# A change to a kernel

A Trainium2 kernel in raw Bass. Each change is traced through the code before it is run; then its result is given, and at the end why.

## The inputs

From the reference program:

~~~python
kernel_name = 'mk_adj_preln_d4_adj_r2_8f47ef'
~~~

The reference program's inputs, by name, type and shape:

~~~text
x: float32 [16, 512, 128]
adj: float32 [512, 512]
L0_gnn_W1: float32 [256, 128]
L0_gnn_b1: float32 [256]
L0_gnn_g1: float32 [256]
L0_gnn_be1: float32 [256]
L0_gnn_W2: float32 [128, 256]
L0_gnn_b2: float32 [128]
L0_gnn_g2: float32 [128]
L0_gnn_be2: float32 [128]
L1_gnn_Wg0: float32 [128, 128]
L1_gnn_bg0: float32 [128]
L1_gnn_Wg1: float32 [128, 128]
L1_gnn_bg1: float32 [128]
L1_gnn_Wih: float32 [4, 512, 128]
L1_gnn_Whh: float32 [4, 512, 128]
L1_gnn_bih: float32 [4, 512]
L1_gnn_bhh: float32 [4, 512]
L2_gnn_alpha_train: float32 [512]
L2_gnn_w: float32 [128, 128]
L2_gnn_d: float32 [128]
L2_gnn_fc_in_w: float32 [128, 128]
L2_gnn_fc_in_b: float32 [128]
L3_gnn_W1: float32 [128, 256]
L3_gnn_W2: float32 [256, 512]
L3_gnn_W3: float32 [512, 128]
~~~

## The kernel

This version passes the check below. Parts that the changes do not touch are left out, as marked.

~~~python
import numpy as np
def graph_stack_kernel(nc, d):
    import concourse.bass as bass
    from concourse import mybir
    from concourse.alu_op_type import AluOpType as ALU
    from contextlib import ExitStack, contextmanager
    from math import comb
    ACT = mybir.ActivationFunctionType
    AX = mybir.AxisListType
    f32, f32r = mybir.dt.float32, mybir.dt.float32r
    P, B, NT, D = d["x"].shape
    N = NT * P
    C1 = d["L0_W1T"].shape[1] // P
# ... lines 14 to 21 left out
    QUADS = B // 4
# ... lines 23 to 26 left out
    rows = {}
    at = 0
    for name, n in (("bih", 4 * SKIPS), ("bhh", 4 * SKIPS), ("b1", C1), ("g1", C1), ("be1", C1), ("b2", 1),
                    ("g2", 1), ("be2", 1), ("bg1", 1), ("alpha", NT), ("d", 1), ("fcb", 1)):
        rows[name] = (at, n)
        at += n
    NVEC = at
    assert d["vectors"].shape == (P, NVEC)
    def as_f32(ap):
        return ap.bitcast(f32)
# ... lines 37 to 40 left out
    with ExitStack() as top:
        def sb(ctx, name, shape, dt=f32, side=None):
            return ctx.enter_context(nc.sbuf_tensor(name, shape, dt, side=side))
# ... lines 44 to 47 left out
        def sem(ctx, name):
            in_stage.append(nc.alloc_semaphore(name=name, num=windows[0][len(in_stage)]))
            return in_stage[-1]
        @contextmanager
        def stage():
            with ExitStack() as ctx:
                yield ctx
            nc.clear_and_free_semaphores(in_stage)
            in_stage.clear()
            windows.append(windows.pop(0))
        bank = [top.enter_context(nc.psum_tensor(f"bank{i}", [P, 512], f32)) for i in range(8)]
# ... lines 59 to 62 left out
        vec = sb(top, "vec", [P, NVEC])
        lstm_bias = sb(top, "lstm_bias", [P, 4 * SKIPS])
        eps_col = sb(top, "eps_col", [P, 1])
# ... lines 66 to 75 left out
        HN = [sb2(top, f"HN{s}", [P, NT, D]) for s in range(2)]
        def col(name, i=0):
            a, n = rows[name]
            return vec[:, a + i:a + i + 1]
# ... lines 80 to 83 left out
        def wait_apart(eng, semaphore, value):
            eng.wait_ge(semaphore, value)
            for engine, passed in s_passed:
                if engine is eng:
                    eng.sem_inc(passed, 1)
        class LN:
            def __init__(self, ctx, tag, by=None):
                self.by = by
                self.steps = 2 if by is None else 3
                self.stats_ready = sem(ctx, tag + "_ln_stats_ready")
                self.mv_ready = sem(ctx, tag + "_ln_mv_ready")
                self.std_ready = sem(ctx, tag + "_ln_std_ready")
                self.rstd_ready = sem(ctx, tag + "_ln_rstd_ready")
                self.xn_ready = [sem(ctx, f"{tag}_ln_xn_ready_{s}") for s in range(2)]
                self.hi_ready = [sem(ctx, f"{tag}_ln_hi_ready_{s}") for s in range(2)]
                self.ready = [sem(ctx, f"{tag}_ln_ready_{s}") for s in range(2)]
        def ln_stats(dve, ln, q, of=None):
# ... lines 101 to 110 left out
        def ln_std(act, ln, q):
            act.wait_ge(ln.mv_ready, q + 1)
            nc.scalar.activation(std[:], mv[:, :, :, 1], ACT.Sqrt, bias=eps_col[:]).then_inc(ln.std_ready, 1)
        def ln_rstd(dve, ln, q):
# ... lines 115 to 118 left out
            nc.vector.reciprocal(rstd[:], std[:]).then_inc(ln.rstd_ready, 1)
            dve.wait_ge(ln.rstd_ready, ln.steps * q + 1)
            if ln.by is not None:
                nc.vector.tensor_tensor(rstd[:], rstd[:], ln.by[:], ALU.mult).then_inc(ln.rstd_ready, 1)
                dve.wait_ge(ln.rstd_ready, ln.steps * q + 2)
            nc.vector.scalar_tensor_tensor(out=shift[:], in0=mv[:, :, :, 0], scalar=-1.0, in1=rstd[:],
                                           op0=ALU.mult, op1=ALU.mult).then_inc(ln.rstd_ready, 1)
        def ln_apply(act, ln, s, q, of=None):
            of = q if of is None else of
            act.wait_ge(ln.rstd_ready, ln.steps * q + ln.steps)
            wait_apart(act, ln.ready[s], q + 1)
            for t in range(NT):
                last = nc.scalar.activation(XN[s][:, t], X[:, bass.ds(2 * of + s, 1), t].rearrange("p a f -> p (a f)"), ACT.Relu,
                                            bias=shift[:, s, t:t + 1], scale=rstd[:, s, t:t + 1])
            last.then_inc(ln.xn_ready[s], 1)
        def ln_split(eng, ln, s, q, used=None, used_at=None):
# ... lines 135 to 137 left out
            eng.tensor_copy(HN[s][0][:], XN[s][:]).then_inc(ln.hi_ready[s], 1)
            eng.wait_ge(ln.hi_ready[s], q + 1)
            eng.tensor_tensor(HN[s][1][:], XN[s][:], as_f32(HN[s][0][:]), ALU.subtract).then_inc(ln.ready[s], 1)
# ... lines 141 to 144 left out
        def ln_first_stats(dve, ln):
            for s in range(2):
                dve.sem_inc(ln.ready[s], 1)
# ... lines 148 to 151 left out
        def ln_taken(eng, ln, applied=1):
# ... lines 153 to 158 left out
            for semaphore, n in counts:
                eng.sem_inc(semaphore, n)
        def ln_split_all(pool, ln, used, per=1):
# ... lines 162 to 173 left out
        def aggregate(out, h, matT):
            for m in range(NT):
                last = products(out, (h[0][:, m], h[1][:, m]), (matT[0][:, m], matT[1][:, m]), m == 0, m == NT - 1)
            return last
# ... lines 178 to 188 left out
        AT = sb2(l1, "AT", [P, NT, N])
        AT_raw = nc.alloc_sbuf_tensor_at("AT_raw", [P, NT, N], f32, offset=AT_at + 4 * NT * N)
        Pn = adj
        PT_first = nc.alloc_sbuf_tensor_at("P_transposed_first", [P, NT, N], f32, offset=AT_at)
# ... lines 193 to 198 left out
        W2T = sb(l0, "W2T", [P, C1, D])
        H1 = sb(l0, "H1", [P, C1, B, N])
        st1 = sb(l0, "st1", [P, C1, B, 6])
        st2 = sb(l0, "st2", [P, B, 6])
        alpha_all = sb(l0, "alpha_all", [P, N])
        bn = sb(l0, "bn", [P, C1 + 1, 2])
        bn_std = sb(l0, "bn_std", [P, C1 + 1])
        bn_rstd = sb(l0, "bn_rstd", [P, C1 + 1])
        bn_scale = sb(l0, "bn_scale", [P, C1 + 1])
        bn_shift = sb(l0, "bn_shift", [P, C1 + 1])
        l0a = l0.enter_context(ExitStack())
        AhT = sb2(l0a, "AhT", [P, NT, N])
        with stage() as c:
            AG = [sb2(c, f"AG{s}", [P, N]) for s in range(2)]
# ... lines 213 to 224 left out
            s_x = [sem(c, f"x_loaded_{k}") for k in range(QUADS + 1)]
# ... lines 226 to 258 left out
            block = c.enter_context(nc.Block())
            @block.sync
            def _(sp):
                def load_x(k, b, n):
                    sp.dma_start(X[:, b:b + n], d["x"][:, b:b + n]).then_inc(s_x[k], 16)
                for t in range(NT):
                    sp.dma_start(As[:, t], d["adj"][:, t]).then_inc(s_A[t], 16)
                load_x(0, 0, 2)
                load_x(1, 2, 2)
                sp.dma_start(alpha_all[:], d["L2_alpha"].partition_broadcast(P)).then_inc(s_al, 16)
                sp.dma_start(W2T[:], d["L0_W2T"]).then_inc(s_w, 16)
                sp.dma_start(wgn[:], d["L1_Wg"]).then_inc(s_w, 16)
                sp.dma_start(bg0_row[:], d["L1_bg0"]).then_inc(s_w, 16)
                for q in range(1, QUADS):
                    load_x(1 + q, 4 * q, 4)
                sp.dma_start(AT_raw[:], d["adjT"]).then_inc(s_adj, 16)
                sp.dma_start(adj[:], d["adj"]).then_inc(s_adj, 16)
                sp.dma_start(wih_raw[:], d["L1_WihT"]).then_inc(s_lw, 16)
                sp.dma_start(whh_raw[:], d["L1_WhhT"][:, 1:SKIPS]).then_inc(s_lw, 16)
                sp.dma_start(wT[:], d["L2_wT"]).then_inc(s_lw, 16)
                sp.dma_start(fc_n[:], d["L2_fc"]).then_inc(s_lw, 16)
                sp.wait_ge(s_lw, 64)
            @block.gpsimd
            def _(pool):
                nc.gpsimd.memset(ident[:], 0.0).then_inc(s_const, 1)
                nc.gpsimd.memset(ones[:], 1.0).then_inc(s_const, 1)
                nc.gpsimd.memset(eps_col[:], EPS).then_inc(s_const, 1)
# ... lines 286 to 290 left out
                def self_loops(t):
                    pool.wait_ge(s_off, t + 1)
                    pool.wait_ge(s_row, t + 1)
                    nc.gpsimd.tensor_tensor(diagonal_block(t), diagonal_block(t), ident[:], ALU.add).then_inc(s_loop, 1)
# ... lines 295 to 302 left out
                nc.gpsimd.tensor_tensor(W1T[1][:], w1n[:], as_f32(W1T[0][:]), ALU.subtract).then_inc(s_wlo, 1)
                half = slice(0, NT // 2)
                wait_apart(pool, ln.xn_ready[0], 1)
                nc.gpsimd.tensor_copy(HN[0][0][:, half], XN[0][:, half]).then_inc(s_half, 1)
                pool.wait_ge(s_half, 1)
                nc.gpsimd.tensor_tensor(HN[0][1][:, half], XN[0][:, half], as_f32(HN[0][0][:, half]), ALU.subtract).then_inc(s_half, 1)
                for t in range(NT):
                    nc.gpsimd.tensor_scalar(rowsum_diag[:, t], ident[:], rowsum[:, t:t + 1], None, ALU.mult).then_inc(s_rd, 1)
# ... lines 311 to 314 left out
                def alphas():
                    pool.wait_ge(s_sig, 2)
                    nc.gpsimd.tensor_scalar(alpha_half[:], alpha_half[:], 0.5 * DT, None, ALU.mult).then_inc(s_P, 1)
                    nc.gpsimd.tensor_scalar(alpha_all[:], alpha_all[:], 0.5 * DT, None, ALU.mult).then_inc(s_P, 1)
                    pool.wait_ge(s_P, 2)
                    nc.gpsimd.tensor_scalar(diag_col[:], alpha_half[:], -1.0, 1.0 - DT, ALU.mult, ALU.add).then_inc(s_P, 1)
                    pool.wait_ge(s_P, 3)
                    pool.wait_ge(s_bc, 1)
                    for t in range(NT):
                        nc.gpsimd.tensor_scalar(Pdiag[:, t], ident[:], diag_col[:, t:t + 1], None, ALU.mult).then_inc(s_P, 1)
                def P_rows(t):
                    if t == 0:
                        pool.wait_ge(s_adj, 32)
                    nc.gpsimd.tensor_scalar(Pn[:, t], adj[:, t], alpha_half[:, t:t + 1], None, ALU.mult).then_inc(s_P, 1)
                    nc.gpsimd.tensor_tensor(PT_first[:, t], AT_raw[:, t], alpha_all[:], ALU.mult).then_inc(s_P, 1)
# ... lines 330 to 347 left out
            def _(pe):
# ... lines 349 to 369 left out
                def agg(q, s):
                    pe.wait_ge(ln.ready[s], q + 2)
                    aggregate(bank[s][:], HN[s], AhT).then_inc(s_agg, 1)
                def pair(q, first, left):
                    for s in range(2):
                        b = 2 * q + s
                        pe.wait_ge(s_alo, b + 1)
                        for h in range(C1):
                            pe.wait_ge(s_h1, C1 * b + h + 1)
                            products(bank[2 + 2 * s + h][:], (W1T[0][:, h * P:(h + 1) * P], W1T[1][:, h * P:(h + 1) * P]),
                                     (AG[s][0][:], AG[s][1][:]), True, True).then_inc(s_w1, 1)
# ... lines 381 to 383 left out
                pe.wait_ge(ln.ready[0], 2)
                for m in range(NT):
                    pe.wait_ge(s_Ahlo, m + 1)
                    last = products(bank[0][:], (HN[0][0][:, m], HN[0][1][:, m]), (AhT[0][:, m], AhT[1][:, m]), m == 0, m == NT - 1)
# ... lines 388 to 397 left out
            @block.scalar
            def _(act):
                act.dma_start(w1n[:], d["L0_W1T"]).then_inc(s_w1n, 16)
                act.dma_start(vec[:], d["vectors"]).then_inc(s_vec, 16)
                act.wait_ge(s_const, 4)
                nc.scalar.activation(bn_std[:, 0:1], eps_col[:], ACT.Sqrt)
                act.wait_ge(s_w1n, 16)
                nc.scalar.activation(W1T[0][:], w1n[:], ACT.Copy).then_inc(s_whi, 1)
                act.wait_ge(s_deg, NT)
                nc.scalar.activation(dstd[:], deg[:], ACT.Sqrt).then_inc(s_dstd, 1)
                act.wait_ge(s_dinv, 1)
                for t in range(2, NT):
                    act.wait_ge(s_loop, t + 1)
                    nc.scalar.activation(As[:, t], As[:, t], ACT.Identity, scale=dinv[:, t:t + 1]).then_inc(s_rows, 1)
                def AhT_hi(u):
                    act.wait_ge(s_AhT, u + 1)
                    nc.scalar.activation(AhT[0][:, u], bank[u][:], ACT.Copy).then_inc(s_Ahhi, 1)
# ... lines 415 to 422 left out
                nc.scalar.activation(Wg0[:, 0], wgn[:, 0], ACT.Copy).then_inc(s_whi, 1)
                nc.scalar.activation(Wg1[0][:], wgn[:, 1], ACT.Copy).then_inc(s_whi, 1)
                act.wait_ge(s_vec, 16)
                a = rows["alpha"][0]
                nc.scalar.activation(alpha_half[:], vec[:, a:a + NT], ACT.Sigmoid).then_inc(s_sig, 1)
                act.wait_ge(s_al, 16)
                nc.scalar.activation(alpha_all[:], alpha_all[:], ACT.Sigmoid).then_inc(s_sig, 1)
                def agg_hi(q, s):
                    act.wait_ge(s_agg, 2 * q + s + 1)
                    nc.scalar.activation(AG[s][0][:], bank[s][:], ACT.Copy).then_inc(s_ahi, 1)
                def h1(q, s):
                    b = 2 * q + s
                    for h in range(C1):
                        wait_apart(act, s_w1, C1 * b + h + 1)
                        out = H1[:, h, bass.ds(b, 1)].rearrange("p a n -> p (a n)")
                        nc.scalar.activation(out, bank[2 + 2 * s + h][:], ACT.Identity, bias=col("b1", h)).then_inc(s_h1, 1)
# ... lines 439 to 451 left out
                act.sem_inc(s_h1, FREE)
# ... lines 453 to 461 left out
            @block.vector
            def _(dve):
                for t in range(NT):
                    dve.wait_ge(s_A[t], 16)
                    nc.vector.tensor_reduce(rowsum[:, t:t + 1], As[:, t], AX.X, ALU.add).then_inc(s_row, 1)
                dve.wait_ge(s_row, NT)
                for u in range(NT):
                    dve.wait_ge(s_col, u + 1)
                    nc.vector.scalar_tensor_tensor(out=deg[:, u:u + 1], in0=rowsum[:, u:u + 1], scalar=1.0, in1=bank[u][:, 0:1],
                                                   op0=ALU.add, op1=ALU.add).then_inc(s_deg, 1)
                dve.wait_ge(s_dstd, 1)
                for s in range(2):
                    nc.vector.reciprocal(dinv2[:, s], dstd[:]).then_inc(s_dinv, 1)
                dve.wait_ge(s_dinv, 2)
                for t in range(2):
                    dve.wait_ge(s_loop, t + 1)
                    nc.vector.tensor_scalar(As[:, t], As[:, t], dinv[:, t:t + 1], None, ALU.mult).then_inc(s_rows, 1)
                dve.wait_ge(s_x[0], 16)
                ln_first_stats(dve, ln)
                ln_rstd(dve, ln, 0)
                for u in range(NT):
                    dve.wait_ge(s_Ahhi, u + 1)
                    nc.vector.tensor_tensor(AhT[1][:, u], bank[u][:], as_f32(AhT[0][:, u]), ALU.subtract).then_inc(s_Ahlo, 1)
                half = slice(NT // 2, NT)
                dve.wait_ge(ln.xn_ready[0], 1)
                nc.vector.tensor_copy(HN[0][0][:, half], XN[0][:, half]).then_inc(ln.hi_ready[0], 1)
                dve.wait_ge(ln.hi_ready[0], 1)
                nc.vector.tensor_tensor(HN[0][1][:, half], XN[0][:, half], as_f32(HN[0][0][:, half]), ALU.subtract).then_inc(ln.ready[0], 1)
                ln_split(nc.vector, ln, 1, 0)
                dve.wait_ge(s_x[1], 16)
                ln_stats(dve, ln, 1)
                ln_rstd(dve, ln, 1)
                def agg_lo(q, s):
                    dve.wait_ge(s_ahi, 2 * q + s + 1)
                    nc.vector.tensor_tensor(AG[s][1][:], bank[s][:], as_f32(AG[s][0][:]), ALU.subtract).then_inc(s_alo, 1)
                def h1_stats(q, s):
                    b = 2 * q + s
                    for h in range(C1):
                        dve.wait_ge(s_h1, FREE + C1 * b + h + 1)
                        nc.vector.bn_stats(st1[:, h, bass.ds(b, 1)].rearrange("p a k -> p (a k)"),
                                           H1[:, h, bass.ds(b, 1)].rearrange("p a n -> p (a n)"))
# ... lines 503 to 514 left out
                dve.wait_ge(s_x[2], 16)
# ... lines 516 to 518 left out
                a, b = rows["bih"][0], rows["bhh"][0]
                nc.vector.tensor_tensor(lstm_bias[:], vec[:, a:a + 4 * SKIPS], vec[:, b:b + 4 * SKIPS], ALU.add)
                dve.wait_ge(s_bc, 1)
                for t in range(NT):
                    nc.vector.tensor_scalar(bias_g0[:, t], bank[7][:, 0:D], rowsum[:, t:t + 1], None, ALU.mult)
                nc.vector.tensor_scalar(bias_g1[:], bank[6][:], col("bg1"), None, ALU.mult)
                dve.wait_ge(s_x[3], 16)
                dve.wait_ge(s_x[4], 16)
                all_pairs(dve, pair)
        l0a.close()
        l2 = top.enter_context(ExitStack())
        Z1 = sb2(l2, "Z1", [P, 4, NT, D], side="right")
        Z1_at = nc.sbuf_top
        PTf = nc.alloc_sbuf_tensor_at("P_transposed", [P, NT, N], f32, offset=Z1_at)
        P2f = nc.alloc_sbuf_tensor_at("P_squared_transposed", [P, NT, N], f32, offset=Z1_at + 4 * NT * N)
# ... lines 534 to 632 stand in the diff
                ln_std(act, ln, 0)
                ln_apply(act, ln, 0, 0)
                power_out(2)
                normed(2)
                ln_apply(act, ln, 1, 0)
                power_out(3)
# ... lines 639 to 675 stand in the diff
                        dve.wait_ge(s_t, 4 + b + 1)
                        xb = X[:, b].rearrange("p t f -> p (t f)")
                        nc.vector.tensor_tensor(xb, bank[s][:], xb, ALU.add).then_inc(s_x, 1)
                nc.vector.tensor_reduce(p1[:], Pn[:], AX.X, ALU.add)
                add(0)
                dve.wait_ge(s_x, 4 + 2)
                ln_first_stats(dve, ln)
                ln_rstd(dve, ln, 0)
                for i in range(1, QUADS):
                    add(i)
        l0.close()
        H = sb(l2, "H", [P, B, N], side="right")
# ... lines 688 to 692 left out
        with stage() as c:
            s_jhi = sem(c, "later_matrix_hi_ready")
            s_fx = sem(c, "first_lstm_x_hi_ready")
            AG = [sb2(c, f"AG1_{s}", [P, N]) for s in range(2)]
# ... lines 697 to 700 left out
            ln = LN(c, "l1")
            s_a1 = sem(c, "l1_first_aggregated")
            s_a1hi = sem(c, "l1_first_agg_hi_ready")
            s_a1lo = sem(c, "l1_first_agg_lo_ready")
# ... lines 705 to 718 left out
            block = c.enter_context(nc.Block())
            @block.tensor
            def _(pe):
                def agg1(q, s):
                    pe.wait_ge(ln.ready[s], q + 2)
                    aggregate(bank[s][:], HN[s], AT).then_inc(s_a1, 1)
                def wg0(q, s):
                    pe.wait_ge(s_a1lo, 2 * q + s + 1)
                    for t in range(NT):
                        cols = slice(t * P, (t + 1) * P)
                        out = bank[G0_BANK[s][t // 2]][:, (t % 2) * 2 * D:(t % 2 + 1) * 2 * D]
                        nc.tensor.matmul(out, AG[s][0][:, cols], Wg0[:].rearrange("p a d -> p (a d)"), start=True, stop=False)
                        last = nc.tensor.matmul(out[:, 0:D], AG[s][1][:, cols], Wg0[:, 0], start=False, stop=True)
                        if t % 2 == 1:
                            last.then_inc(s_g0, 1)
                def agg2(q, s):
                    pe.wait_ge(s_h1lo, 2 * q + s + 1)
                    pe.wait_ge(s_t2, 2 * q + s + 1)
                    aggregate(bank[4 + s][:], G1[s], AT).then_inc(s_a2, 1)
# ... lines 738 to 740 left out
                def cube_part(u, begin, end):
                    for k in range(begin, end):
                        last = nc.tensor.matmul(bank[u][:], Pn[:, k, u * P:(u + 1) * P], P2f[:, k], start=(k == 0), stop=(k == NT - 1))
                    if end == NT:
                        last.then_inc(s_cube, 1)
                def pair(q, first, left):
                    wg0(q, 0)
                    if not first:
                        wg1(q - 1, 1)
                    if left:
                        agg1(q + 1, 0)
                    wg0(q, 1)
                    if not left:
                        cube_part(0, 0, 2)
                    agg2(q, 0)
                    if left:
                        agg1(q + 1, 1)
                    else:
# ... lines 759 to 765 stand in the diff
                wg1(PAIRS - 1, 1)
# ... lines 767 to 775 stand in the diff
                def agg2_hi(q, s):
                    act.wait_ge(s_a2, 2 * q + s + 1)
                    nc.scalar.activation(AG2[s][0][:], bank[4 + s][:], ACT.Copy).then_inc(s_a2hi, 1)
                def H_out(q, s):
                    b = 2 * q + s
                    wait_apart(act, s_t2, 2 + b + 1)
                    nc.scalar.activation(H[:, bass.ds(b, 1)].rearrange("p a n -> p (a n)"), T2[s][:], ACT.Relu).then_inc(s_H, 1)
                def pair(q, first, left):
                    if not first:
# ... lines 785 to 789 left out
                    if left:
                        agg1_hi(q + 1, 0)
                    if left >= 2:
                        ln_std(act, ln, q + 2)
                    h1_hi(q, 1)
                    if left >= 2:
                        ln_apply(act, ln, 0, q + 2)
                    agg2_hi(q, 0)
                    if left >= 2:
                        ln_apply(act, ln, 1, q + 2)
                    if left:
# ... lines 801 to 811 stand in the diff
                act.wait_ge(s_t1, 2 * PAIRS)
                nc.scalar.activation(P3_first[:].rearrange("p t f -> p (t f)"), bank[0][:], ACT.Copy)
                H_out(PAIRS - 1, 0)
                H_out(PAIRS - 1, 1)
            @block.gpsimd
            def _(pool):
                ln_split_all(pool, ln, s_a1)
                pool.wait_ge(s_H, 2 + 1)
                nc.gpsimd.tensor_copy(first_x[0][:], H[:, 0]).then_inc(s_fx, 1)
                jobs = [(wih_raw[:, k], WihT[0][:, k], WihT[1][:, k]) for k in range(SKIPS)]
                jobs += [(whh_raw[:, k], WhhT[0][:, k], WhhT[1][:, k]) for k in range(SKIPS - 1)]
                jobs += [(PTf[:, u], PT[0][:, u], PT[1][:, u]) for u in range(NT)]
                for k, (raw, hi, lo) in enumerate(jobs):
                    nc.gpsimd.tensor_copy(hi, raw).then_inc(s_jhi, 1)
                    pool.wait_ge(s_jhi, k + 1)
                    nc.gpsimd.tensor_tensor(lo, raw, as_f32(hi), ALU.subtract)
                pool.wait_ge(s_fx, 1)
# ... lines 829 to 837 stand in the diff
                        parts = bank[G0_BANK[s][half]][:].rearrange("p (t a f) -> p t a f", t=2, a=2)
                        dve.wait_ge(s_g0, 2 * (2 * q + s) + half + 1)
                        nc.vector.tensor_tensor(T0[:, ts], parts[:, :, 0], bias_g0[:, ts], ALU.add).then_inc(s_t0, 1)
                    for half in range(2):
                        ts = slice(2 * half, 2 * half + 2)
                        parts = bank[G0_BANK[s][half]][:].rearrange("p (t a f) -> p t a f", t=2, a=2)
                        dve.wait_ge(s_t0, 2 * (2 * q + s) + half + 1)
                        last = nc.vector.tensor_tensor(T1[s][:, ts], parts[:, :, 1], T0[:, ts], ALU.add)
                    last.then_inc(s_t1, 1)
                def h1_lo(q, s):
                    dve.wait_ge(s_h1hi, 2 * q + s + 1)
                    nc.vector.scalar_tensor_tensor(out=G1[s][1][:], in0=T1[s][:], scalar=0.0, in1=as_f32(G1[s][0][:]),
                                                   op0=ALU.max, op1=ALU.subtract).then_inc(s_h1lo, 1)
                def agg2_lo(q, s):
                    dve.wait_ge(s_a2hi, 2 * q + s + 1)
                    nc.vector.tensor_tensor(AG2[s][1][:], bank[4 + s][:], as_f32(AG2[s][0][:]), ALU.subtract).then_inc(s_a2lo, 1)
                def t2(q, s):
                    dve.wait_ge(s_g1, 2 * q + s + 1)
                    dve.wait_ge(s_H, 2 * q + s + 1)
                    nc.vector.tensor_tensor(T2[s][:], bank[4 + s][:], bias_g1[:], ALU.add).then_inc(s_t2, 1)
                def pair(q, first, left):
# ... lines 859 to 866 left out
                        ln_stats(dve, ln, q + 2)
                    if left:
                        agg1_lo(q + 1, 0)
                    t1(q, 1)
                    if left >= 2:
                        ln_rstd(dve, ln, q + 2)
                    h1_lo(q, 1)
                    agg2_lo(q, 0)
                    if left:
# ... lines 876 to 884 stand in the diff
                t2(PAIRS - 1, 0)
                t2(PAIRS - 1, 1)
        class Span:
            def __init__(self, p, before):
                self.p = p
                self.W = N // p
                self.sizes = {1: [1] * 8, 2: [2] * 4, 3: [3, 3, 2], 4: [4, 4]}[p]
                assert 2 * sum(self.sizes) == B
                self.ITERS = len(self.sizes)
# ... lines 894 to 914 left out
            def columns(self, h, i, t, s):
                p = self.p
                return h[:, slice(*self.batches(i, s)), t:t + (self.W - 1) * p + 1:p]
# ... lines 918 to 937 left out
        with stage() as c:
# ... lines 939 to 952 left out
            hs = [sb2(c, f"lstm_hs_{s}", [P, N]) for s in range(2)]
            SLOTS = 3
            xs = [[first_x if (k, s) == (0, 0) else sb2(c, f"lstm_x{k}_{s}", [P, N]) for k in range(SLOTS)] for s in range(2)]
            s_xhi = [sem(c, f"lstm_x_hi_ready_{s}") for s in range(2)]
            s_x = [sem(c, f"lstm_x_split_{s}") for s in range(2)]
# ... lines 958 to 965 left out
            block = c.enter_context(nc.Block())
# ... lines 967 to 972 left out
            @block.gpsimd
            def _(pool):
                def split_x(w, i, t, s):
# ... lines 976 to 988 left out
                    nc.gpsimd.tensor_tensor(lo, x, as_f32(hi), ALU.subtract).then_inc(s_x[s], 1)
                def scaled(k):
                    for j in range(3 * k, 3 * k + 3):
                        last = nc.gpsimd.tensor_scalar(F_and_R(STEPS - j), F_and_R(STEPS - j), float(comb(STEPS, j)), None, ALU.mult)
                    last.then_inc(s_scaled, 1)
                def multiples(i):
                    if i >= 1:
                        pool.wait_ge(s_mp, i)
                    for j in range(STEPS - i):
                        last = nc.gpsimd.tensor_scalar(XN[j // NT][:, j % NT], Q(i), DT * comb(i + j, j), None, ALU.mult)
                    last.then_inc(s_qt, 1)
                def sums(i):
# ... lines 1001 to 1003 left out
                    for k in range((STEPS - i + NT - 1) // NT):
                        js = slice(NT * k, min(NT * (k + 1), STEPS - i))
                        last = nc.gpsimd.tensor_tensor(C[:, js, 0], C[:, js, 0], XN[k][:, 0:js.stop - js.start], ALU.add)
# ... lines 1007 to 1015 left out
                pool.sem_inc(s_xhi[0], 1)
                pool.sem_inc(s_x[0], 1)
# ... lines 1018 to 1023 left out
            @block.tensor
            def _(pe):
# ... lines 1026 to 1053 left out
                def turn(w, i):
                    for n, (t, s) in enumerate(w.steps):
                        last_order = w.before.order(-1) if i == 0 and t == 0 and w.before else w.order(t - 1)
                        x = slot(w, i, t, s)
                        pe.wait_ge(s_x[s], w.done(i, t) + 1)
# ... lines 1059 to 1088 left out
            def _(act):
                def gate_out(w, i, t, s, n, g):
                    act.wait_ge(s_mm[s], w.gates(i, t) + n + 1)
                    out = gate_g[s] if g == G_ else bank[4 * s + g]
                    nc.scalar.activation(out[:, 0:w.cc(i)], bank[4 * s + g][:, 0:w.cc(i)], ACT.Tanh if g == G_ else ACT.Sigmoid,
                                         bias=lstm_bias[:, 4 * (w.p - 1) + g:4 * (w.p - 1) + g + 1]).then_inc(s_gate[s], 1)
                def tanh_cell(w, i, t, s):
                    act.wait_ge(s_cell[s], w.done(i, t) + 1)
                    nc.scalar.activation(th[s][:, 0:w.cc(i)], cell[s][:, 0:w.cc(i)], ACT.Tanh).then_inc(s_th[s], 1)
                def turn(w, i):
                    for n, (t, s) in enumerate(w.steps):
                        early = 1 if t == 0 and (w.p == 1 or s == 0) else 0
                        for m, g in enumerate(w.order(t)):
                            if m == early and prior(w, i, n):
                                tanh_cell(*prior(w, i, n))
                            gate_out(w, i, t, s, m, g)
                        if early == len(w.order(t)):
                            tanh_cell(*prior(w, i, n))
                for s in range(2):
                    act.sem_inc(s_gate[s], 4)
                for n, (w, i) in enumerate(turns):
                    if n == spans[0].ITERS:
                        act.wait_ge(s_p2, 1)
                        nc.scalar.activation(P3f[:, 1], bank[1][:], ACT.Copy).then_inc(s_p2c, 1)
                    turn(w, i)
                tanh_cell(*prior(spans[-1], spans[-1].ITERS, 0))
            @block.vector
            def _(dve):
                def new_cell(w, i, t, s):
                    done = 4 + w.gates(i, t)
                    c_, i_, f_, g_ = (v[:, 0:w.cc(i)] for v in (cell[s], bank[4 * s + I_], bank[4 * s + F_], gate_g[s]))
                    if t == 0:
                        dve.wait_ge(s_gate[s], done + 2)
                        nc.vector.tensor_tensor(c_, i_, g_, ALU.mult).then_inc(s_cell[s], 1)
                    else:
# ... lines 1124 to 1126 left out
                        nc.vector.tensor_tensor(i_, i_, g_, ALU.mult).then_inc(s_dve[s], 1)
                        dve.wait_ge(s_dve[s], w.sums0 + (w.p - 1) * i + t)
                        nc.vector.tensor_tensor(c_, i_, c_, ALU.add).then_inc(s_cell[s], 1)
                def new_h(w, i, t, s):
# ... lines 1131 to 1133 left out
                    nc.vector.tensor_tensor(out, o_, w.view(th[s], i), ALU.mult).then_inc(s_hf[s], 1)
                def split_h(w, i, t, s):
                    if t < w.p - 1:
                        dve.wait_ge(s_hf[s], w.done(i, t) + 1)
                        nc.vector.tensor_copy(hs[s][0][:, 0:w.cc(i)], bank[4 * s + O_][:, 0:w.cc(i)]).then_inc(s_hhi[s], 1)
                        dve.wait_ge(s_hhi[s], w.sums0 + (w.p - 1) * i + t + 1)
                        nc.vector.tensor_tensor(hs[s][1][:, 0:w.cc(i)], bank[4 * s + O_][:, 0:w.cc(i)], as_f32(hs[s][0][:, 0:w.cc(i)]),
                                                ALU.subtract).then_inc(s_h[s], 1)
# ... lines 1142 to 1164 left out
                nc.vector.tensor_scalar(d_col[:], col("d"), 0.0, 1.0, ALU.max, ALU.min).then_inc(s_wts, 1)
                dve.wait_ge(s_wts, 1)
                nc.vector.tensor_scalar(wTd[:], wT[:], d_col[:], DT, ALU.mult, ALU.mult).then_inc(s_wts, 1)
# ... lines 1168 to 1176 left out
        def placed(name, shape, at, dt=f32r):
            n = 4 * int(np.prod(shape[1:]))
            return nc.alloc_sbuf_tensor_at(name, shape, dt, offset=at), at + n
        WqT_lo, at = placed("WqT_lo", [P, NT, N], PT_at)
        WqT_hi, at = placed("WqT_hi", [P, NT, N], at)
        WqT = (WqT_hi, WqT_lo)
        W_raw, W_split, at = [], [], P2T_at
        for name, shape in (("W1s", [P, H3A * P]), ("W2s", [P, H3A, H3B * P]), ("W3s", [P, H3B, D])):
            hi, at = placed(name + "_hi", shape, at)
            W_raw.append(placed(name + "_raw", shape, at, f32)[0])
            lo, at = placed(name + "_lo", shape, at)
# ... lines 1188 to 1196 left out
        with stage() as c:
# ... lines 1198 to 1207 left out
            s_pow = sem(c, "P_cubed_tile_done")
# ... lines 1209 to 1224 left out
            s_y = sem(c, "l2_y_done")
# ... lines 1226 to 1238 left out
            block = c.enter_context(nc.Block())
# ... lines 1240 to 1242 left out
            def _(sp):
                sp.wait_ge(s_pow, NT // 2)
                sp.dma_start(adj[:], d["adjT"]).then_inc(s_adj, 16)
                sp.wait_ge(s_y, KB * B)
                sp.dma_start(W_raw[0][:], d["L3_W1"]).then_inc(s_w3, 16)
                sp.dma_start(W_raw[1][:], d["L3_W2"]).then_inc(s_w3, 16)
                sp.dma_start(W_raw[2][:], d["L3_W3"]).then_inc(s_w3, 16)
                sp.wait_ge(s_adj, 16)
                sp.wait_ge(s_w3, 48)
            @block.tensor
            def _(pe):
# ... lines 1254 to 1258 left out
                def cube_tile(u):
                    for k in range(NT):
                        last = nc.tensor.matmul(bank[4 + u][:], Pn[:, k, u * P:(u + 1) * P], P2f[:, k], start=(k == 0), stop=(k == NT - 1))
                    last.then_inc(s_pow, 1)
                def y(q, s):
                    pe.wait_ge(ln.ready[s], q + 2)
                    for t in range(NT):
                        last = nc.tensor.transpose(bank[3 * s][:, t * P:(t + 1) * P], XN[s][:, t], ident[:])
                    last.then_inc(s_y, 1)
                    aggregate(bank[3 * s + 1][:], HN[s], PT).then_inc(s_y, 1)
                    aggregate(bank[3 * s + 2][:], HN[s], P2T).then_inc(s_y, 1)
# ... lines 1270 to 1291 left out
                def first_u1(s):
                    pe.wait_ge(ln.ready[s], PAIRS + 2)
                    pe.wait_ge(s_Tlo, NT)
                    aggregate(bank[4 * s][:], HN[s], WqT).then_inc(s_u1, 1)
# ... lines 1296 to 1321 left out
                pe.sem_inc(s_ht, H_EARLY)
# ... lines 1323 to 1326 left out
                pe.wait_ge(s_hx, B)
# ... lines 1328 to 1336 left out
            def _(act):
                def y_hi(q, s):
                    for k in range(KB):
                        act.wait_ge(s_y, KB * (2 * q + s) + k + 1)
                        if k == 0 and (not isinstance(q, int) or q > 0):
                            act.wait_ge(s_w, NT * (2 * q + s - 1))
                        nc.scalar.activation(Y[s][k][0][:], bank[3 * s + k][:], ACT.Copy).then_inc(s_yhi, 1)
                def z_hi(q, s, h):
                    act.wait_ge(s_we, 2 + NT * (2 * q + s) + NT)
                    nc.scalar.activation(Z[0][:, 2 * h + s], WF[:, KI - 1, 2 * h + s], ACT.Copy).then_inc(s_zhi, 1)
                def first_u1_hi(s):
                    act.wait_ge(s_w, NT * B)
                    act.wait_ge(s_u1, s + 1)
                    nc.scalar.activation(U1[s][0][:], bank[4 * s][:], ACT.Copy).then_inc(s_u1hi, 1)
                def quad(g, more):
# ... lines 1352 to 1369 left out
                    for t in range(NT):
                        act.wait_ge(s_t1, NT * g + t + 1)
                        nc.scalar.activation(Z1[0][:, :, t], WF[:, 1, :, t], ACT.Copy).then_inc(s_z1hi, 1)
# ... lines 1373 to 1406 left out
            def _(pool):
# ... lines 1408 to 1457 left out
            def _(dve):
# ... lines 1459 to 1546 left out
        with stage() as c:
# ... lines 1548 to 1571 left out
            block = c.enter_context(nc.Block())
# ... lines 1573 to 1579 left out
            def _(pe):
# ... lines 1581 to 1658 left out
            def _(act):
# ... lines 1660 to 1718 left out
            def _(pool):
                ln_split_all(pool, ln, s_u1)
            @block.vector
            def _(dve):
# ... lines 1723 to 1782 left out
            def _(sp):
                with sp.Fori(0, QUADS) as g:
                    for t in range(NT):
                        sp.wait_ge(s_fo, 1 + NT * g + t + 1)
                        sp.dma_start(d["out"][:, t, bass.ds(4 * g, 4)], X[:, bass.ds(4 * g, 4), t]).then_inc(s_out, 16)
                sp.wait_ge(s_out, 16 * NT * QUADS)
def laid_out(v):
    P = 128
    def tiles(a):
        return a.reshape(-1, P, a.shape[1]).transpose(1, 0, 2)
    B, N, D = v["x"].shape
# ... lines 1794 to 1814 left out
def kernel(**inputs):
# ... lines 1816 to 1819 left out
    B, N, D = inputs["x"].shape
# ... lines 1821 to 1829 left out
~~~

## The check

Each version is built for the chip and then run in the instruction-level simulator with its race detector on. The run must end, and the outputs must be finite and agree with the reference within bounds. A version can fail by a data race, a semaphore race, a deadlock, NaN or inf, wrong values, a read of memory that it has not written, or a refusal by the build. The simulator fills memory that was never written with NaN and refuses most reads of bytes that still belong to an earlier tile. The race detector takes semaphore waits and drains, with what follows from them, as order. Queue order serves between TensorE's matmuls and transposes, except in the row-tile case below; on another engine it does not order a compute instruction's write after an earlier compute instruction's read, whatever the distance. It also counts as data races, when nothing orders them, two engines on one PSUM bank and 32-partition quadrant, reads included; two matmuls from different row tiles of one tiling mode into one bank and quadrant; and two Pool instructions in which different Q7 cores both read or both write the same 16 partitions, the cores being counted from each operand's start partition. A wait on an engine's compute instruction covers its earlier compute instructions. Most reads of SBUF or PSUM bytes last written under another tensor's name are refused, padding included.

## Change 1, to the kernel above

~~~diff
--- before.py
+++ after.py
@@ -534,99 +534,55 @@
         P3f = PTf
         with stage() as c:
             Y1 = [sb(c, f"Y1_{s}", [P, C1, N]) for s in range(4)]
-            s_mv = sem(c, "bn1_mv_ready")
-            s_std = sem(c, "bn1_std_ready")
-            s_sc = sem(c, "bn1_scale_ready")
+            Y2 = [y[:, 0] for y in Y1]
+            s_mv = [sem(c, f"bn{n}_mv_ready") for n in (1, 2)]
+            s_std = [sem(c, f"bn{n}_std_ready") for n in (1, 2)]
+            s_sc = [sem(c, f"bn{n}_scale_ready") for n in (1, 2)]
             s_y = sem(c, "bn1_applied")
             s_w2 = sem(c, "w2_done")
             s_o = sem(c, "out2_ready")
+            s_olate = sem(c, "late_out2_ready")
             s_jhi = sem(c, "matrix_hi_ready")
-            s_pow = sem(c, "first_P_squared_tile_done")
+            s_jlo = sem(c, "matrix_lo_ready")
+            s_pow = sem(c, "P_squared_tile_done")
+            s_pow2 = sem(c, "first_P_squared_tile_copied")
+            s_y2 = sem(c, "bn2_applied")
+            s_t = sem(c, "bn2_transposed")
+            s_x = sem(c, "l0_x_added")
+            s_a1 = sem(c, "l1_first_batch_aggregated")
+            ln = LN(c, "first_l1")
+            LATE = 2
             block = c.enter_context(nc.Block())
             @block.scalar
             def _(act):
-                act.wait_ge(s_mv, 1)
-                nc.scalar.activation(bn_std[:, 0:C1], bn[:, 0:C1, 1], ACT.Sqrt, bias=eps_col[:]).then_inc(s_std, 1)
-                act.wait_ge(s_sc, 4)
+                act.wait_ge(s_mv[0], 1)
+                nc.scalar.activation(bn_std[:, 0:C1], bn[:, 0:C1, 1], ACT.Sqrt, bias=eps_col[:]).then_inc(s_std[0], 1)
+                act.wait_ge(s_sc[0], 4)
                 def bn1(b):
                     if b >= 4:
                         act.wait_ge(s_w2, b - 3)
                     for h in range(C1):
                         nc.scalar.activation(Y1[b % 4][:, h], H1[:, h, b], ACT.Relu,
                                              bias=bn_shift[:, h:h + 1], scale=bn_scale[:, h:h + 1]).then_inc(s_y, 1)
-                for b in range(B):
-                    bn1(b)
-                    if b == 2:
-                        act.wait_ge(s_pow, 1)
-                        nc.scalar.activation(P2f[:, 0], bank[7][:], ACT.Copy)
-            @block.gpsimd
-            def _(pool):
-                pool.wait_ge(s_sc, 4)
-                nc.gpsimd.tensor_copy(PTf[:], PT_first[:]).then_inc(s_jhi, 1)
-                pool.wait_ge(s_pow, 1)
-                pool.wait_ge(s_jhi, 1)
-                for u in range(NT):
-                    nc.gpsimd.tensor_copy(AT[0][:, u], AT_raw[:, u]).then_inc(s_jhi, 1)
-                    pool.wait_ge(s_jhi, u + 2)
-                    nc.gpsimd.tensor_tensor(AT[1][:, u], AT_raw[:, u], as_f32(AT[0][:, u]), ALU.subtract)
-            @block.vector
-            def _(dve):
-                for h in range(C1):
-                    last = nc.vector.bn_aggr(bn[:, h], st1[:, h].rearrange("p b k -> p (b k)"))
-                last.then_inc(s_mv, 1)
-                dve.wait_ge(s_std, 1)
-                nc.vector.reciprocal(bn_rstd[:, 0:C1], bn_std[:, 0:C1]).then_inc(s_sc, 1)
-                dve.wait_ge(s_sc, 1)
-                g, be = rows["g1"][0], rows["be1"][0]
-                nc.vector.tensor_tensor(bn_scale[:, 0:C1], bn_rstd[:, 0:C1], vec[:, g:g + C1], ALU.mult).then_inc(s_sc, 1)
-                dve.wait_ge(s_sc, 2)
-                nc.vector.tensor_tensor(bn_shift[:, 0:C1], bn[:, 0:C1, 0], bn_scale[:, 0:C1], ALU.mult).then_inc(s_sc, 1)
-                dve.wait_ge(s_sc, 3)
-                nc.vector.tensor_tensor(bn_shift[:, 0:C1], vec[:, be:be + C1], bn_shift[:, 0:C1], ALU.subtract).then_inc(s_sc, 1)
-                def out2(b):
-                    dve.wait_ge(s_w2, b + 1)
-                    nc.vector.tensor_scalar(H1[:, 0, b], bank[b % 4][:], col("b2"), None, ALU.add).then_inc(s_o, 1)
-                    dve.wait_ge(s_o, b + 1)
-                    nc.vector.bn_stats(st2[:, b], H1[:, 0, b])
-                for b in range(B):
-                    out2(b)
-            @block.tensor
-            def _(pe):
-                for k in range(NT):
-                    last = nc.tensor.matmul(bank[7][:], Pn[:, k, 0:P], PT_first[:, k], start=(k == 0), stop=(k == NT - 1))
-                last.then_inc(s_pow, 1)
-                for b in range(B):
-                    if b >= 4:
-                        pe.wait_ge(s_o, b - 3)
-                    for h in range(C1):
-                        pe.wait_ge(s_y, C1 * b + h + 1)
-                        last = nc.tensor.matmul(bank[b % 4][:], W2T[:, h], Y1[b % 4][:, h], start=(h == 0), stop=(h == C1 - 1))
-                    last.then_inc(s_w2, 1)
-        with stage() as c:
-            Y2 = [sb(c, f"Y2_{s}", [P, N]) for s in range(4)]
-            s_mv = sem(c, "bn2_mv_ready")
-            s_std = sem(c, "bn2_std_ready")
-            s_sc = sem(c, "bn2_scale_ready")
-            s_y = sem(c, "bn2_applied")
-            s_t = sem(c, "bn2_transposed")
-            s_x = sem(c, "l0_x_added")
-            s_pow = sem(c, "P_squared_tile_done")
-            ln = LN(c, "first_l1")
-            block = c.enter_context(nc.Block())
-            @block.scalar
-            def _(act):
-                act.wait_ge(s_mv, 1)
-                nc.scalar.activation(bn_std[:, C1:C1 + 1], bn[:, C1, 1:2], ACT.Sqrt, bias=eps_col[:]).then_inc(s_std, 1)
-                act.wait_ge(s_sc, 4)
                 def normed(i):
                     for s in range(4):
                         b = 4 * i + s
                         act.wait_ge(s_t, b + 1)
-                        nc.scalar.activation(Y2[s][:], H1[:, 0, b], ACT.Identity,
-                                             bias=bn_shift[:, C1:C1 + 1], scale=bn_scale[:, C1:C1 + 1]).then_inc(s_y, 1)
+                        nc.scalar.activation(Y2[s], H1[:, 0, b], ACT.Identity,
+                                             bias=bn_shift[:, C1:C1 + 1], scale=bn_scale[:, C1:C1 + 1]).then_inc(s_y2, 1)
                 def power_out(u):
-                    act.wait_ge(s_pow, u)
-                    nc.scalar.activation(P2f[:, u], bank[4 + u][:], ACT.Copy)
+                    act.wait_ge(s_pow, u + 1)
+                    nc.scalar.activation(P2f[:, u], bank[7 if u == 0 else 4 + u][:], ACT.Copy).then_inc(s_pow2, 1)
+                for b in range(B):
+                    bn1(b)
+                    if b == 2:
+                        power_out(0)
+                for b in range(B - LATE, B):
+                    act.wait_ge(s_w2, b + 1)
+                    nc.scalar.activation(H1[:, 0, b], bank[b % 4][:], ACT.Identity, bias=col("b2")).then_inc(s_olate, 1)
+                act.wait_ge(s_mv[1], 1)
+                nc.scalar.activation(bn_std[:, C1:C1 + 1], bn[:, C1, 1:2], ACT.Sqrt, bias=eps_col[:]).then_inc(s_std[1], 1)
+                act.wait_ge(s_sc[1], 4)
                 normed(0)
                 normed(1)
                 power_out(1)
@@ -639,37 +595,82 @@
                 normed(3)
             @block.gpsimd
             def _(pool):
+                pool.wait_ge(s_sc[0], 4)
+                nc.gpsimd.tensor_copy(PTf[:], PT_first[:]).then_inc(s_jhi, 1)
+                pool.wait_ge(s_pow, 1)
+                pool.wait_ge(s_jhi, 1)
+                for u in range(NT):
+                    nc.gpsimd.tensor_copy(AT[0][:, u], AT_raw[:, u]).then_inc(s_jhi, 1)
+                    pool.wait_ge(s_jhi, u + 2)
+                    nc.gpsimd.tensor_tensor(AT[1][:, u], AT_raw[:, u], as_f32(AT[0][:, u]), ALU.subtract).then_inc(s_jlo, 1)
                 ln_split(pool, ln, 0, 0)
                 ln_split(pool, ln, 1, 0)
             @block.tensor
             def _(pe):
                 def power_tile(u):
+                    PT_of = PT_first if u == 0 else PTf
                     for k in range(NT):
-                        last = nc.tensor.matmul(bank[4 + u][:], Pn[:, k, u * P:(u + 1) * P], PTf[:, k], start=(k == 0), stop=(k == NT - 1))
+                        last = nc.tensor.matmul(bank[7 if u == 0 else 4 + u][:], Pn[:, k, u * P:(u + 1) * P], PT_of[:, k],
+                                                start=(k == 0), stop=(k == NT - 1))
                     last.then_inc(s_pow, 1)
-                pe.sem_inc(s_t, 4)
-                for i in range(QUADS):
-                    if i < NT - 1:
-                        power_tile(1 + i)
+                def turned(i):
                     for s in range(4):
                         b = 4 * i + s
-                        pe.wait_ge(s_y, b + 1)
+                        pe.wait_ge(s_y2, b + 1)
                         pe.wait_ge(s_x, b + 1)
                         for t in range(NT):
                             last = nc.tensor.transpose(bank[s][:, t * P:(t + 1) * P], Y2[s][:, t * P:(t + 1) * P], ident[:])
                         last.then_inc(s_t, 1)
+                power_tile(0)
+                for b in range(B):
+                    if b >= 4:
+                        pe.wait_ge(s_o, b - 3)
+                    for h in range(C1):
+                        pe.wait_ge(s_y, C1 * b + h + 1)
+                        last = nc.tensor.matmul(bank[b % 4][:], W2T[:, h], Y1[b % 4][:, h], start=(h == 0), stop=(h == C1 - 1))
+                    last.then_inc(s_w2, 1)
+                pe.sem_inc(s_t, 4)
+                pe.wait_ge(s_jhi, 1)
+                power_tile(1)
+                turned(0)
+                power_tile(2)
+                turned(1)
+                pe.wait_ge(s_pow2, 1)
+                power_tile(3)
+                turned(2)
+                pe.wait_ge(s_jlo, NT)
+                pe.wait_ge(ln.ready[0], 1)
+                aggregate(bank[4][:], HN[0], AT).then_inc(s_a1, 1)
+                turned(3)
             @block.vector
             def _(dve):
+                def scale_and_shift(n, hs, g, be):
+                    dve.wait_ge(s_std[n], 1)
+                    nc.vector.reciprocal(bn_rstd[:, hs], bn_std[:, hs]).then_inc(s_sc[n], 1)
+                    dve.wait_ge(s_sc[n], 1)
+                    nc.vector.tensor_tensor(bn_scale[:, hs], bn_rstd[:, hs], g, ALU.mult).then_inc(s_sc[n], 1)
+                    dve.wait_ge(s_sc[n], 2)
+                    nc.vector.tensor_tensor(bn_shift[:, hs], bn[:, hs, 0], bn_scale[:, hs], ALU.mult).then_inc(s_sc[n], 1)
+                    dve.wait_ge(s_sc[n], 3)
+                    nc.vector.tensor_tensor(bn_shift[:, hs], be, bn_shift[:, hs], ALU.subtract).then_inc(s_sc[n], 1)
+                for h in range(C1):
+                    last = nc.vector.bn_aggr(bn[:, h], st1[:, h].rearrange("p b k -> p (b k)"))
+                last.then_inc(s_mv[0], 1)
+                g, be = rows["g1"][0], rows["be1"][0]
+                scale_and_shift(0, slice(0, C1), vec[:, g:g + C1], vec[:, be:be + C1])
+                def out2(b):
+                    if b < B - LATE:
+                        dve.wait_ge(s_w2, b + 1)
+                        nc.vector.tensor_scalar(H1[:, 0, b], bank[b % 4][:], col("b2"), None, ALU.add).then_inc(s_o, 1)
+                        dve.wait_ge(s_o, b + 1)
+                    else:
+                        dve.wait_ge(s_olate, b - (B - LATE) + 1)
+                    nc.vector.bn_stats(st2[:, b], H1[:, 0, b])
+                for b in range(B):
+                    out2(b)
                 dve.sem_inc(s_x, 4)
-                nc.vector.bn_aggr(bn[:, C1], st2[:].rearrange("p b k -> p (b k)")).then_inc(s_mv, 1)
-                dve.wait_ge(s_std, 1)
-                nc.vector.reciprocal(bn_rstd[:, C1:C1 + 1], bn_std[:, C1:C1 + 1]).then_inc(s_sc, 1)
-                dve.wait_ge(s_sc, 1)
-                nc.vector.tensor_tensor(bn_scale[:, C1:C1 + 1], bn_rstd[:, C1:C1 + 1], col("g2"), ALU.mult).then_inc(s_sc, 1)
-                dve.wait_ge(s_sc, 2)
-                nc.vector.tensor_tensor(bn_shift[:, C1:C1 + 1], bn[:, C1, 0:1], bn_scale[:, C1:C1 + 1], ALU.mult).then_inc(s_sc, 1)
-                dve.wait_ge(s_sc, 3)
-                nc.vector.tensor_tensor(bn_shift[:, C1:C1 + 1], col("be2"), bn_shift[:, C1:C1 + 1], ALU.subtract).then_inc(s_sc, 1)
+                nc.vector.bn_aggr(bn[:, C1], st2[:].rearrange("p b k -> p (b k)")).then_inc(s_mv[1], 1)
+                scale_and_shift(1, slice(C1, C1 + 1), col("g2"), col("be2"))
                 def add(i):
                     for s in range(4):
                         b = 4 * i + s
@@ -759,7 +760,7 @@
                         cube_part(0, 2, 3)
                     agg2(q, 1)
                     wg1(q, 0)
-                agg1(0, 0)
+                pe.sem_inc(s_a1, 1)
                 agg1(0, 1)
                 all_pairs(pe, pair)
                 cube_part(0, 3, NT)
@@ -767,9 +768,9 @@
                 cube_part(1, 0, NT)
             @block.scalar
             def _(act):
-                def agg1_hi(q, s):
+                def agg1_hi(q, s, at=None):
                     act.wait_ge(s_a1, 2 * q + s + 1)
-                    nc.scalar.activation(AG[s][0][:], bank[s][:], ACT.Copy).then_inc(s_a1hi, 1)
+                    nc.scalar.activation(AG[s][0][:], bank[s if at is None else at][:], ACT.Copy).then_inc(s_a1hi, 1)
                 def h1_hi(q, s):
                     act.wait_ge(s_t1, 2 * q + s + 1)
                     nc.scalar.activation(G1[s][0][:], T1[s][:], ACT.Relu).then_inc(s_h1hi, 1)
@@ -801,11 +802,11 @@
                         agg1_hi(q + 1, 1)
                 act.sem_inc(s_H, 2)
                 ln_taken(act, ln)
+                agg1_hi(0, 0, 4)
                 ln_std(act, ln, 1)
                 ln_apply(act, ln, 0, 1)
-                agg1_hi(0, 0)
+                agg1_hi(0, 1)
                 ln_apply(act, ln, 1, 1)
-                agg1_hi(0, 1)
                 all_pairs(act, pair)
                 agg2_hi(PAIRS - 1, 1)
                 act.wait_ge(s_cube, 1)
@@ -829,9 +830,9 @@
                 nc.gpsimd.tensor_tensor(first_x[1][:], H[:, 0], as_f32(first_x[0][:]), ALU.subtract)
             @block.vector
             def _(dve):
-                def agg1_lo(q, s):
+                def agg1_lo(q, s, at=None):
                     dve.wait_ge(s_a1hi, 2 * q + s + 1)
-                    nc.vector.tensor_tensor(AG[s][1][:], bank[s][:], as_f32(AG[s][0][:]), ALU.subtract).then_inc(s_a1lo, 1)
+                    nc.vector.tensor_tensor(AG[s][1][:], bank[s if at is None else at][:], as_f32(AG[s][0][:]), ALU.subtract).then_inc(s_a1lo, 1)
                 def t1(q, s):
                     for half in range(2):
                         ts = slice(2 * half, 2 * half + 2)
@@ -876,9 +877,9 @@
                         agg1_lo(q + 1, 1)
                 dve.sem_inc(s_t2, 2)
                 ln_taken(dve, ln)
+                agg1_lo(0, 0, 4)
                 ln_stats(dve, ln, 1)
                 ln_rstd(dve, ln, 1)
-                agg1_lo(0, 0)
                 agg1_lo(0, 1)
                 all_pairs(dve, pair)
                 agg2_lo(PAIRS - 1, 1)
~~~

### Trace

1. Diff in order, with B=16 (from `2 * sum(self.sizes) == B` with eight ones), QUADS=4, N=512, NT=4.
 - Two stages are merged. `Y2` becomes `y[:, 0]` of the four `Y1` buffers; the semaphores come in pairs; `s_olate`, `s_jlo`, `s_pow2`, `s_y2`, `s_a1` are new; `ln` "first_l1" moves here; LATE=2.
 - Scalar: bn1, `power_out(0)` after b=2, late outputs for b=14 and 15, then batch-norm 2, `normed` and `power_out`.
 - Pool: PTf copy, AT split with `s_jlo`, then two `ln_split` calls.
 - Tensor: power tiles into banks 7, 5, 6, 7, w2 into banks 0-3, transposes into banks 0-3, and a new `aggregate(bank[4][:], HN[0], AT)`.
 - Vector: `scale_and_shift`, and `out2` without outputs for b=14 and 15.
 - Next stage: `agg1(0, 0)` becomes `pe.sem_inc(s_a1, 1)`; `agg1_hi` and `agg1_lo` read bank 4 for (0,0), and their order changes.

2. Y2 over Y1. Can `normed(0)` overwrite Y1[s][:, 0] while PE still reads it? The free credit `pe.sem_inc(s_t, 4)` is a sequencer operation and does not prove the last w2 matmuls complete. ACT has however already passed `act.wait_ge(s_w2, b + 1)` for b=15, that is s_w2 ≥ 16, an increment attached to the last w2 matmul. All Y1 reads are covered.

3. Late outputs. ACT writes `H1[:, 0, b]` for b=14, which its own bn1(14) read earlier; queue order on ACT does not order a write after a read. The wait s_w2 ≥ 15 comes from a matmul that waited `s_y` ≥ C1*14+h+1, which bn1(14) raised on completion. The order therefore runs ACT to PE to ACT. DVE's `bn_stats` for b=14 waits s_olate ≥ 1 and for b=15 s_olate ≥ 2.

4. Banks 0-3. PE at b=4 waits s_o ≥ 1 and at b=15 s_o ≥ 12; DVE raises s_o to 14 in all, so no wait starves. Banks 2 and 3 are read by ACT for b=14 and 15, while DVE reads bank 1 at b=13: different banks. `turned(0)` rewrites bank 0 after s_y2 ≥ 1. That activation follows s_sc[1] ≥ 4, itself following the final `bn_aggr`, hence every `out2`, and it follows ACT's own late reads on the queue; its completion covers them. s_y2 does this.

5. Bank 7 and P2f. power_tile(0) raises s_pow to 1, and `power_out(0)` waits 1 and raises s_pow2. power_tile(3) reuses bank 7 behind `pe.wait_ge(s_pow2, 1)`. power_out(1), (2) and (3) wait s_pow ≥ 2, 3 and 4. power_tile(1) reads PTf after s_jhi ≥ 1, the Pool copy. Tiles 2 and 3 inherit that wait.

6. AT over PT_first. Pool writes AT[0] (at AT_at, the bytes of PT_first) after s_pow ≥ 1, so power_tile(0) has finished, and after s_jhi ≥ 1, so its own copy has finished. AT[1][:, u] overwrites AT_raw[:, u] after the high copy waited with s_jhi ≥ u+2. The NT `then_inc(s_jlo, 1)` give 4, and PE waits `s_jlo, NT`, so AT is complete for the aggregate.

7. Possible deadlock in the interleaving. ACT: normed(0), normed(1), power_out(1), ln_std, ln_apply 0, power_out(2), normed(2), ln_apply 1, power_out(3), normed(3). PE: tiles 1 and 2 around turned(0), turned(1), tile 3, turned(2), aggregate, turned(3). normed(1) needs s_t ≥ 5 to 8 from turned(0); normed(2) needs turned(1); power_out(3) needs tile 3, issued before turned(2). normed(3) needs turned(2), also earlier than the aggregate. DVE's `ln_first_stats` needs s_x ≥ 6, which is add(0) after turned(0). No cycle appears.

8. HN[0] for the new aggregate. Who writes it, and does `pe.wait_ge(ln.ready[0], 1)` cover that writer? Pool's `ln_split(pool, ln, 0, 0)` writes HN[0][0], raises hi_ready, then writes HN[0][1] with `.then_inc(ln.ready[s], 1)`. But `ln_first_stats` also does `dve.sem_inc(ln.ready[s], 1)`, and this stage calls `ln_first_stats(dve, ln)`. The values are thus 0, then 1 from DVE (the "buffer free" credit), then 2 from the split. `ln_apply` uses the 1: `wait_apart(act, ln.ready[s], q + 1)` with q=0 runs before XN is even written, so the split, which consumes XN, must bring the second increment. The other readers agree: `pe.wait_ge(ln.ready[0], 2)` in the first stage and `ln.ready[s], q + 2` in `agg` and `agg1`. The removed `agg1(0, 0)` belonged to a stage waiting for 2.

9. Does anything else order Pool's split before PE's read? s_jlo is raised before `ln_split` on Pool, so it says nothing of it. turned(2) waits s_y2 ≥ 9 to 12; normed(2) follows ACT's ln_apply(0), so XN[0] is ordered, yet XN is only the split's input. s_x and s_pow2 come from DVE and ACT, and neither prints a wait on the split. Of Pool's increments after `ln_split` begins, PE waits only on ready at the value DVE alone supplies. Pool's writes to HN[0][0] and HN[0][1] and PE's reads are therefore unordered.

10. Could the wait count as a semaphore race instead? Pool's increment comes after DVE's: the split needs XN, which ACT writes after its wait for ready ≥ 1. DVE's increment alone meets the threshold first, so the increments are not ambiguous. Uninitialised data is not met first either, since HN[0] was written under the same name in the first stage; stale values would be finite.

11. Next stage. `pe.sem_inc(s_a1, 1)` stands for the aggregate of the earlier block, and agg1(0,1) raises it to 2. `agg2(0, 0)` overwrites bank 4 after s_h1lo ≥ 1, which runs back through t1, s_g0 and wg0 to s_a1lo, raised by DVE's read of bank 4, itself after ACT's. That closes. The semaphore window sizes are on lines left out.

12. Weighing: one fault, in the added aggregate, whose threshold of 1 is the free credit rather than the split's completion. The missing order holds on every schedule, so the race detector should report Pool's writes of HN[0] against PE's reads. Wrong values would only follow. Forecast: a data race.

Verdict before the run: it fails with a data race (chance of passing: 4 in 100).

### Result

The version failed with a data race.

~~~text
RaceCondition: Single-core race (core 0)
READ(st2) without proper synchronization with prior op WRITE(st2) which is DVE instruction #260, but this READ is only synchronized with DVE instructions through #259.
Prior Instruction I-1725 : DVE BNStats wait:S[out2_ready]>=14 out=[dt.float32@st2_set+78:[[96, 128], [1, 6]]] in=[dt.float32@H1_set+6656:[[16384, 128], [1, 512]]] 
Current Instruction I-1731 : DVE BNStatsAggregate out=[dt.float32@bn_set+4:[[6, 128], [1, 2]]] in=[dt.float32@st2_set:[[96, 128], [1, 96]]]  update:S[bn2_mv_ready]++1
~~~

## Trying a fix

The DVE `bn_aggr` reads all 96 columns of `st2`, while `bn_stats` #260 wrote columns 78 to 83, that is b = 13, after its wait for out2_ready 14. That wait covers DVE only through #259, the b = 13 `tensor_scalar`. The `bn_stats` of 14 and 15 wait on `s_olate` from ACT, which through PE follows `s_o` only up to 12, so they cover nothing later. Merging the stages removed the boundary that had ordered the statistics. The repair needs a completion: the last `bn_stats` raises `s_o` from 14 to 15, and DVE waits for 15, which covers every earlier one and needs no new semaphore. The second edit cures the separate fault of steps 8 and 9: `ln.ready[0]` is 1 by DVE's credit, so PE must wait for 2, Pool's split.

~~~diff
--- before.py
+++ after.py
@@ -640,5 +640,5 @@
                 turned(2)
                 pe.wait_ge(s_jlo, NT)
-                pe.wait_ge(ln.ready[0], 1)
+                pe.wait_ge(ln.ready[0], 2)
                 aggregate(bank[4][:], HN[0], AT).then_inc(s_a1, 1)
                 turned(3)
@@ -666,7 +666,9 @@
                     else:
                         dve.wait_ge(s_olate, b - (B - LATE) + 1)
-                    nc.vector.bn_stats(st2[:, b], H1[:, 0, b])
+                    return nc.vector.bn_stats(st2[:, b], H1[:, 0, b])
                 for b in range(B):
-                    out2(b)
+                    last = out2(b)
+                last.then_inc(s_o, 1)
+                dve.wait_ge(s_o, B - LATE + 1)
                 dve.sem_inc(s_x, 4)
                 nc.vector.bn_aggr(bn[:, C1], st2[:].rearrange("p b k -> p (b k)")).then_inc(s_mv[1], 1)
~~~

The wait for 15 can be met only once the b = 15 statistics complete. PE waits on `s_o` for at most 12, and the extra increment follows DVE's wait for 14, so it races with none. Pool's split needs only work before `turned(3)`, so the wait for 2 closes no cycle. What remains is a third fault hidden by the merge, or one in left-out lines such as the bank table; that risk is moderate to small. Chance of passing: 86 in 100.

The patched version passed the check.

The run confirms the two hunks together; neither was run alone, and the patched version was not run on a chip. The patch cures both faults and keeps the whole change. It gives up only the unordered start of `bn_aggr` beside the last `bn_stats`, and the start of the aggregate before Pool's split. The last `bn_stats` could instead raise `s_mv[1]`, with Vector waiting for 1 and Scalar for 2.

## Why change 1 failed

The rule, from the check: queue order on Vector does not order a read after a write; a wait on the last writer does, and covers the earlier ones. Before the change, `bn_aggr` stood in a second `with stage() as c:` with no wait in front of it, and that version passes the check, so it was the boundary between the blocks that ordered it.

For `HN[0]` the rule is that a threshold must count the free credit as well as the producer's increment.

A chip may be harmed at b=15, with no Vector datapath instruction in between: the Trainium skill's VectorE page measured stale same-engine reads after writes, though not with `bn_stats`. One intervening operation removed them there, so the b=13 pair may be harmless.

The trace in hindsight. The forecast was right by a wrong cause: steps 8 and 9 rested it on `HN[0]`, while the message names `st2`. Step 4 holds for the banks, since Scalar's wait on `s_sc[1]` covers Vector's earlier instructions, every `out2` among them. It did not ask whether `bn_aggr` itself was ordered after them, and no step tested the read of `st2`. Step 12 is false in "one fault" (at least two) and in "the race detector should report Pool's writes of HN[0]": it reported `st2`. The second fault follows from the code, since the credit alone meets `ln.ready[0]` ≥ 1; the patched version waits for 2 and does not have it. The two were not run apart. Step 11 left the semaphore windows open; the patched version, with the change's semaphores and no further one, built.

To carry over. When two stages are merged, list every two accesses to the same bytes that the boundary separated, at least one of them a write, on one engine or on two, and the other pairs that the check counts, such as two engines on one PSUM bank and 32-partition quadrant, reads included. Except where TensorE's queue order serves, require a wait or a drain that covers the earlier access, here a wait on the final `bn_stats` before `bn_aggr`. A producer moved to another engine can take away the self-wait that covered earlier instructions.
